# A change to a kernel

A Trainium2 kernel in Tile for eight cores. Each change is traced through the code before it is run; then its result is given, and at the end why.

## The inputs

From the reference program:

~~~python
kernel_name = 'mk_seq_preln_d1_jaxref_r4_37a244'
_drawn_inputs = setup_float32
def setup_float32(seed: int=0):
    np.random.seed(seed)
    _w = jnp.asarray
    def _L0_attn_setup():
        import jax, jax.numpy as jnp
        import numpy as np
        EPS = 1e-06
        def _feature_map(x):
            return jax.nn.elu(x) + 1.0
        key = jax.random.key(0)
        ks = jax.random.split(key, 4)
        B, L, C = (4, 2048, 256)
        s = 1.0 / np.sqrt(C)
        x = jax.random.normal(ks[0], (B, L, C), dtype=jnp.float32)
        Wq = jax.random.normal(ks[1], (C, C), dtype=jnp.float32) * s
        Wk = jax.random.normal(ks[2], (C, C), dtype=jnp.float32) * s
        Wv = jax.random.normal(ks[3], (C, C), dtype=jnp.float32) * s
        bq = jnp.zeros((C,), jnp.float32)
        bk = jnp.zeros((C,), jnp.float32)
        bv = jnp.zeros((C,), jnp.float32)
        return {'x': x, 'Wq': Wq, 'bq': bq, 'Wk': Wk, 'bk': bk, 'Wv': Wv, 'bv': bv}
    _L0_attn_in = _L0_attn_setup()
    def _L0_ffn_setup():
        import jax, jax.numpy as jnp
        import numpy as np
        D_MODEL = 256
        NUM_EXPERTS = 8
        HIDDEN = 1024
        TOP_K = 2
        key = jax.random.key(0)
        ks = jax.random.split(key, 6)
        x = jax.random.normal(ks[0], (2, 256, D_MODEL), dtype=jnp.float32)
        gate_w = jax.random.normal(ks[1], (NUM_EXPERTS, D_MODEL), dtype=jnp.float32) * (1.0 / np.sqrt(D_MODEL))
        w1 = jax.random.normal(ks[2], (NUM_EXPERTS, HIDDEN, D_MODEL), dtype=jnp.float32) * (1.0 / np.sqrt(D_MODEL))
        b1 = jax.random.normal(ks[3], (NUM_EXPERTS, HIDDEN), dtype=jnp.float32) * 0.01
        w2 = jax.random.normal(ks[4], (NUM_EXPERTS, D_MODEL, HIDDEN), dtype=jnp.float32) * (1.0 / np.sqrt(HIDDEN))
        b2 = jax.random.normal(ks[5], (NUM_EXPERTS, D_MODEL), dtype=jnp.float32) * 0.01
        return {'x': x, 'gate_w': gate_w, 'w1': w1, 'b1': b1, 'w2': w2, 'b2': b2}
    _L0_ffn_in = _L0_ffn_setup()
    _d = {'L0_attn_x': _L0_attn_in['x'], 'L0_attn_Wq': _L0_attn_in['Wq'], 'L0_attn_bq': _L0_attn_in['bq'], 'L0_attn_Wk': _L0_attn_in['Wk'], 'L0_attn_bk': _L0_attn_in['bk'], 'L0_attn_Wv': _L0_attn_in['Wv'], 'L0_attn_bv': _L0_attn_in['bv'], 'L0_ffn_gate_w': _L0_ffn_in['gate_w'], 'L0_ffn_w1': _L0_ffn_in['w1'], 'L0_ffn_b1': _L0_ffn_in['b1'], 'L0_ffn_w2': _L0_ffn_in['w2'], 'L0_ffn_b2': _L0_ffn_in['b2']}
    _x0 = _d['L0_attn_x']
    _d['L0_attn_x'] = jax.random.normal(jax.random.fold_in(jax.random.key(0), 1), (1, 4096, 256), dtype=_x0.dtype)
    del _x0
    return _d
def setup_float32(seed=0):
    import zlib
    import numpy as np
    out = dict(_drawn_inputs(seed))
    spreads = {'L0_attn_bq': (0.0, 0.8), 'L0_attn_bk': (0.0, 0.8), 'L0_attn_bv': (0.0, 0.1)}
    factors = {'L0_attn_Wq': 2.801, 'L0_ffn_b1': 8.0, 'L0_ffn_b2': 8.0}
    for name, (base, spread) in spreads.items():
        noise = np.random.default_rng([zlib.crc32(name.encode()), seed]).standard_normal(out[name].shape)
        drawn = base * np.exp(spread * noise) if base else spread * noise
        out[name] = jnp.asarray(drawn.astype(out[name].dtype))
    for name, factor in factors.items():
        out[name] = (out[name] * factor).astype(out[name].dtype)
    return out
def setup_inputs():
    return {k: jnp.asarray(v).astype(jnp.bfloat16) for k, v in setup_float32(0).items()}
~~~

## The kernel

This version passes the check below.

~~~python
import ml_dtypes
import numpy as np
from concourse import mybir
import concourse.bass as bass
from concourse.libnrt import PhysicalAddress, get_dma_mask_from_physical, logical_to_physical_core_id
BF = mybir.dt.bfloat16
F16 = mybir.dt.float16
F32 = mybir.dt.float32
I32 = mybir.dt.int32
U32 = mybir.dt.uint32
ACT = mybir.ActivationFunctionType
ALU = mybir.AluOpType
ET = mybir.EngineType
AX = mybir.AxisListType
G8 = [list(range(8))]
NE = 8
def input_shard_spec():
    c = ("core_a", "core_b", "hbm")
    return {
        "L0_attn_x": (None, c, None),
        "L0_ffn_w1": (c, None, None),
        "L0_ffn_w2": (c, None, None),
    }
def kernel(tc, ins, outs):
    nc = tc.nc
    x = ins["L0_attn_x"]
    out = outs[0]
    with (
        tc.sbuf_pool(name="cst", bufs=1) as cp,
        tc.sbuf_pool(name="ovl", bufs=1) as op,
        tc.psum_pool(name="gen", bufs=6) as gp,
        tc.psum_pool(name="acc", bufs=1) as qp,
    ):
        def bank(dt=F32):
            t = gp.tile([128, 512 if dt == F32 else 1024], dt, name="bank", tag="bank")
            return t
        top = [0]
        def early(name, shape, dt):
            n = 4 if dt == F32 else 2
            for d in shape[1:]:
                n *= d
            t = op.tile(shape, dt, name=name, offset=top[0])
            top[0] += (n + 31) // 32 * 32
            assert top[0] <= 32768
            return t
        RB = 65536
        RC = RB + 16384
        manual = tc.manual_schedule()
        manual.__enter__()
        xs = early("xs", [128, 4, 256], BF)
        wkv = early("wkv", [128, 2, 512], BF)
        w1s = op.tile([128, 8, 256], BF, name="w1s", offset=RB)
        wq = early("wq", [128, 2, 256], BF)
        rows = cp.tile([96, 128], BF, name="rows")
        w2s = op.tile([128, 2, 1024], BF, name="w2s", offset=RB + 4096)
        bkv = cp.tile([128, 512], BF, name="bkv")
        bqr = cp.tile([128, 256], BF, name="bqr")
        two = cp.tile([128, 128], BF, name="two")
        ones = cp.tile([128, 128], BF, name="ones")
        nc.vector.memset(ones[:], 1.0)
        nc.vector.memset(bkv[:], 0.0)
        nc.vector.memset(bkv[0:2, 0:256], 1.0)
        nc.gpsimd.memset(bqr[:], 0.0)
        nc.gpsimd.memset(bqr[0:2, :], 1.0)
        nc.vector.memset(two[:], 0.0)
        nc.vector.memset(two[0:2, :], 1.0)
        xv = x[0].rearrange("(p i) d -> p i d", p=128)
        w1v = ins["L0_ffn_w1"][0].rearrange("(n p) d -> p n d", p=128)
        for i in range(4):
            (nc.scalar if i == 3 else nc.sync).dma_start(out=xs[:, i, :], in_=xv[:, i, :])
        nc.scalar.preload_act_table_set("natural_log_exp_and_others")
        nc.scalar.dma_start(out=bkv[0:1, 0:256], in_=ins["L0_attn_bk"][:].unsqueeze(0))
        nc.scalar.dma_start(out=bkv[0:1, 256:512], in_=ins["L0_attn_bv"][:].unsqueeze(0))
        nc.sync.dma_start(out=wkv[:, :, 0:256], in_=ins["L0_attn_Wk"].rearrange("(k p) c -> p k c", p=128))
        nc.sync.dma_start(out=w1s[:, 0:1, :], in_=w1v[:, 0:1, :])
        nc.sync.dma_start(out=wkv[:, :, 256:512], in_=ins["L0_attn_Wv"].rearrange("(k p) c -> p k c", p=128))
        nc.sync.dma_start(out=wq[:], in_=ins["L0_attn_Wq"].rearrange("(k p) c -> p k c", p=128))
        nc.sync.dma_start(out=bqr[0:1, :], in_=ins["L0_attn_bq"][:].unsqueeze(0))
        nc.sync.dma_start(out=w2s[:], in_=ins["L0_ffn_w2"][0].rearrange("(m p) h -> p m h", p=128))
        nc.sync.dma_start(out=w1s[:, 1:8, :], in_=w1v[:, 1:8, :])
        nc.sync.dma_start(out=rows[80:96, :], in_=ins["L0_ffn_gate_w"].rearrange("e (j p) -> (e j) p", p=128))
        nc.sync.dma_start(out=rows[0:64, :], in_=ins["L0_ffn_b1"].rearrange("e (j p) -> (e j) p", p=128))
        nc.sync.dma_start(out=rows[64:80, :], in_=ins["L0_ffn_b2"].rearrange("e (j p) -> (e j) p", p=128))
        one = ones[:]
        eps = cp.tile([128, 1], F32, name="eps")
        nc.vector.memset(eps[:], 1e-5)
        neg1 = cp.tile([128, 1], F32, name="neg1")
        nc.vector.memset(neg1[:], -1.0)
        dif = cp.tile([128, 128], F32, name="dif")
        nc.gpsimd.iota(dif[:], [[1, 128]], base=0, channel_multiplier=-1, allow_small_or_imprecise_dtypes=True)
        ident = cp.tile([128, 128], BF, name="ident")
        nc.vector.tensor_scalar(out=ident[:], in0=dif[:], scalar1=0.0, scalar2=None, op0=ALU.is_equal)
        vaug = early("vaug", [128, 4, 8, 33], BF)
        epr = cp.tile([128, 8, 33], BF, name="epr")
        hi = float(np.asarray(1e-6 / 128, dtype=ml_dtypes.bfloat16))
        nc.gpsimd.memset(epr[:], 0.0)
        nc.gpsimd.memset(epr[0:64, :, 32:33], hi)
        nc.gpsimd.memset(epr[64:128, :, 32:33], (1e-6 - 64 * hi) / 64)
        hdif = cp.tile([128, 4], F32, name="hdif")
        nc.gpsimd.iota(hdif[:], [[-32, 4]], base=0, channel_multiplier=1, allow_small_or_imprecise_dtypes=True)
        iota8 = cp.tile([128, 8], F32, name="iota8")
        nc.gpsimd.iota(iota8[:], [[1, 8]], base=0, channel_multiplier=0, allow_small_or_imprecise_dtypes=True)
        iota1 = cp.tile([128, 512], F16, name="iota1")
        nc.gpsimd.iota(iota1[:], [[1, 512]], base=1, channel_multiplier=0, allow_small_or_imprecise_dtypes=True)
        sid = cp.tile([128, 8], F32, name="sid")
        nc.gpsimd.iota(sid[:], [[128, 8]], base=0, channel_multiplier=1, allow_small_or_imprecise_dtypes=True)
        pm = [op.tile([128, 4, 512], BF, name=f"pm{e}", offset=32768 + 4096 * e) for e in range(NE)]
        def clear(*es):
            for e in es:
                nc.gpsimd.memset(pm[e][:].rearrange("p i c -> p (i c)").bitcast(F32), 0.0)
        clear(0, 1, 2, 3)
        pmx = cp.tile([128, 4, 1536], BF, name="pmx")
        cum = cp.tile([128, 9], F32, name="cum")
        nc.gpsimd.memset(cum[:, 0:1], 0.0)
        zer = cp.tile([128, 8], F32, name="zer")
        wte = cp.tile([128, 4, 10], BF, name="wte")
        nc.gpsimd.iota(wte[:, :, 8], [[0, 4]], base=1, channel_multiplier=1, allow_small_or_imprecise_dtypes=True)
        nc.gpsimd.iota(wte[:, :, 9], [[128, 4]], base=0, channel_multiplier=0, allow_small_or_imprecise_dtypes=True)
        nc.gpsimd.memset(zer[:], 0.0)
        ypair = qp.tile([128, 2, 512], F32, name="ypair")
        ypsum = [ypair[:, m, :] for m in range(2)]
        wide = ones[:].unsqueeze(1).to_broadcast([128, 4, 128])
        for u in range(7):
            nc.tensor.matmul(ypsum[u % 2][:].rearrange("p (a c) -> p a c", a=4), lhsT=one, rhs=wide, start=True, stop=True)
        def rstd(out, tmp, var):
            nc.scalar.activation(out=tmp, in_=var, func=ACT.Ln, bias=eps[:])
            nc.scalar.activation(out=out, in_=tmp, func=ACT.Exp, scale=-0.5)
        st = cp.tile([128, 4, 6], F32, name="st")
        mv = cp.tile([128, 4, 2], F32, name="mv")
        lnv = cp.tile([128, 4], F32, name="lnv")
        rs = cp.tile([128, 4], F32, name="rs")
        xn = early("xn", [128, 4, 256], BF)
        xnt = early("xnt", [128, 2, 512], BF)
        tbs = [bank(BF) for _ in range(2)]
        kps = [bank() for _ in range(2)]
        vps = [bank() for _ in range(2)]
        sqx = cp.tile([128, 256], F32, name="sqx")
        sx = cp.tile([128, 2], F32, name="sx")
        mx2 = cp.tile([128, 1], F32, name="mx2")
        for c, f in enumerate((ACT.Copy, ACT.Square)):
            nc.scalar.activation(out=sqx[:], in_=xs[:, 3, :], func=f, accum_out=sx[:, c:c + 1])
        for i in range(2):
            nc.vector.bn_stats(out=st[:, i, :], in_=xs[:, i, :])
        for i in range(2):
            nc.vector.bn_aggr(out=mv[:, i, :], in_=st[:, i, :])
        nc.vector.scalar_tensor_tensor(out=mx2[:], in0=sx[:, 0:1], scalar=1.0 / 65536.0, in1=sx[:, 0:1], op0=ALU.mult, op1=ALU.mult)
        nc.vector.bn_stats(out=st[:, 2, :], in_=xs[:, 2, :])
        nc.vector.scalar_tensor_tensor(out=mv[:, 3, 1:2], in0=sx[:, 1:2], scalar=1.0 / 256.0, in1=mx2[:], op0=ALU.mult, op1=ALU.subtract)
        nc.vector.bn_aggr(out=mv[:, 2, :], in_=st[:, 2, :])
        nc.vector.tensor_scalar(out=mv[:, 3, 0:1], in0=sx[:, 0:1], scalar1=1.0 / 256.0, scalar2=None, op0=ALU.mult)
        pieces = [(0, 1), (1, 2), (2, 4), (4, 6), (6, 8)]
        w1o = [op.tile([128, 2, hi - lo, 128], BF, name=f"w1o{lo}", offset=RB + 8192 + 512 * lo) for lo, hi in pieces]
        w2o = op.tile([128, 2048], BF, name="w2o", offset=RB + 12288)
        rstd(rs[:, 0:2], lnv[:, 0:2], mv[:, 0:2, 1])
        def bias(ts, b, c):
            nc.tensor.matmul(ts[b][:].rearrange("p (i c) -> p i c", i=2), lhsT=two[:], rhs=bkv[:, c:c + 256].unsqueeze(1).to_broadcast([128, 2, 256]), start=True, stop=False, skip_group_check=True)
        def project(ts, b, c):
            for u in range(2):
                for k in range(2):
                    nc.tensor.matmul(ts[b][:, u * 256:(u + 1) * 256], lhsT=xnt[:, k, b * 256 + u * 128:b * 256 + (u + 1) * 128], rhs=wkv[:, k, c:c + 256], start=False, stop=(k == 1), skip_group_check=True)
        def turn_xn(b):
            for u in range(2):
                for k in range(2):
                    nc.tensor.transpose(tbs[b][:, k * 256 + u * 128:k * 256 + u * 128 + 128], xn[:, 2 * b + u, k * 128:(k + 1) * 128], ident[:])
        bias(kps, 0, 0)
        bias(kps, 1, 0)
        rstd(rs[:, 2:4], lnv[:, 2:4], mv[:, 2:4, 1])
        ex = [early(f"ex{b}", [128, 512], BF) for b in range(2)]
        kf = early("kf", [128, 4, 256], BF)
        for i in range(4):
            nc.vector.tensor_scalar(out=xn[:, i, :], in0=xs[:, i, :], scalar1=mv[:, i, 0:1], scalar2=rs[:, i:i + 1], op0=ALU.subtract, op1=ALU.mult)
        for k in range(2):
            nc.tensor.transpose(tbs[0][:, k * 128:(k + 1) * 128], xn[:, 0, k * 128:(k + 1) * 128], ident[:])
        for k in range(2):
            nc.tensor.matmul(ypsum[1][:, k * 128:(k + 1) * 128], lhsT=xn[:, 1, k * 128:(k + 1) * 128], rhs=ident[:], start=True, stop=True)
        bias(vps, 0, 256)
        for k in range(2):
            nc.tensor.matmul(ypsum[0][:, k * 128:(k + 1) * 128], lhsT=w1s[:, 0, k * 128:(k + 1) * 128], rhs=ident[:], start=True, stop=True)
        turn_xn(1)
        bias(vps, 1, 256)
        for u, src in enumerate((tbs[0], ypsum[1])):
            nc.scalar.activation(out=xnt[:, :, u * 128:(u + 1) * 128], in_=src[:, 0:256].rearrange("p (k t) -> p k t", k=2), func=ACT.Copy)
        nc.vector.tensor_copy(out=xnt[:, :, 256:512], in_=tbs[1][:, 0:512].rearrange("p (k t) -> p k t", k=2))
        nc.vector.tensor_copy(out=w1o[0][:].rearrange("p k j t -> p (k j t)"), in_=ypsum[0][:, 0:256])
        upper = cp.tile([128, 128], BF, name="upper")
        nc.vector.tensor_scalar(out=upper[:], in0=dif[:], scalar1=0.0, scalar2=None, op0=ALU.is_gt)
        nc.vector.memset(vaug[:, :, :, 32:33], 1.0)
        hge = cp.tile([128, 4], F32, name="hge")
        nc.vector.tensor_scalar(out=hge[:], in0=hdif[:], scalar1=0.0, scalar2=None, op0=ALU.is_ge)
        hmask = cp.tile([128, 4], F32, name="hmask")
        nc.vector.scalar_tensor_tensor(out=hmask[:], in0=hdif[:], scalar=32.0, in1=hge[:], op0=ALU.is_lt, op1=ALU.mult)
        kvg = early("kvg", [128, 8, 66], F32)
        w1g = [cp.tile([128, 8, 256 * (hi - lo)], BF, name=f"w1g{lo}") for lo, hi in pieces]
        w2g = [cp.tile([128, 8, 1024], BF, name=f"w2g{b}") for b in range(2)]
        coll = tc.collective(replica_groups=G8, shared_outs=[kvg[:], *[w[:] for w in w1g + w2g]], sems=8)
        cc = coll.__enter__()
        incs = {}
        def send(n, dst, src):
            incs[n] = (cc.sems[n], cc.remote_dma_broadcast_einops(dst, src, remote_sem=cc.sems[n], repeat="R p f -> S p R f"), dst)
        def recv(n):
            sem, inc, dst = incs[n]
            cc.wait_inc(sem, inc, acquire=[dst])
        send(1, w1g[0][:], w1o[0][:].rearrange("p k j t -> p (k j t)"))
        clear(4, 5)
        for ts, c in ((kps, 0), (vps, 256)):
            for b in range(2):
                project(ts, b, c)
        for b in range(2):
            nc.scalar.activation(out=ex[b][:], in_=kps[b][:], func=ACT.Exp, bias=neg1[:])
            nc.vector.scalar_tensor_tensor(out=kf[:, 2 * b:2 * b + 2, :].rearrange("p i c -> p (i c)"), in0=ex[b][:], scalar=1.0, in1=kps[b][:], op0=ALU.min, op1=ALU.max)
        for b in range(2):
            nc.scalar.activation(out=vaug[:, 2 * b:2 * b + 2, :, 0:32], in_=vps[b][:].rearrange("p (i h c) -> p i h c", i=2, h=8), func=ACT.Copy)
        qf = [early(f"qf{h}", [128, 512], BF) for h in range(2)]
        exq = [early(f"exq{hh}", [128, 512], BF) for hh in range(2)]
        qps = []
        def query(hh):
            ps = bank()
            qps.append(ps)
            nc.tensor.matmul(ps[:].rearrange("p (a c) -> p a c", a=4), lhsT=bqr[:, hh * 128:(hh + 1) * 128], rhs=wide, start=True, stop=False)
            for k in range(2):
                nc.tensor.matmul(ps[:], lhsT=wq[:, k, hh * 128:(hh + 1) * 128], rhs=xnt[:, k, :], start=False, stop=(k == 1))
            nc.scalar.activation(out=exq[hh][:], in_=ps[:], func=ACT.Exp, bias=neg1[:])
        query(0)
        kvp = ypsum[1]
        for i in range(4):
            for hh in range(2):
                nc.tensor.matmul(kvp[:, hh * 256:hh * 256 + 132], lhsT=kf[:, i, hh * 128:(hh + 1) * 128], rhs=vaug[:, i, 4 * hh:4 * hh + 4, :].rearrange("p h c -> p (h c)"), start=(i == 0 and hh == 0), stop=(i == 3), skip_group_check=True)
        query(1)
        kvc = cp.tile([128, 2, 33], F32, name="kvc")
        kvv = kvp[:].rearrange("p (h c) -> p h c", h=2)
        for b in range(4):
            nc.vector.tensor_copy(out=kvc[32 * b:32 * b + 32, :, :], in_=kvv[32 * b:32 * b + 32, :, 33 * b:33 * b + 33])
        send(0, kvg[:], kvc[:].rearrange("p h c -> p (h c)"))
        def turn_w1(q, copy):
            lo, hi = pieces[q]
            n = hi - lo
            ps = bank(BF)
            for k in range(2):
                for j in range(n):
                    c = (k * n + j) * 128
                    nc.tensor.transpose(ps[:, c:c + 128], w1s[:, lo + j, k * 128:(k + 1) * 128], ident[:])
            flat = w1o[q][:].rearrange("p k j t -> p (k j t)")
            copy(flat, ps[:, 0:256 * n])
            send(1 + q, w1g[q][:], flat)
        def act_copy(out, in_):
            nc.scalar.activation(out=out, in_=in_, func=ACT.Copy)
        def dve_copy(out, in_):
            nc.vector.tensor_copy(out=out, in_=in_)
        nc.vector.scalar_tensor_tensor(out=qf[0][:], in0=exq[0][:], scalar=1.0, in1=qps[0][:], op0=ALU.min, op1=ALU.max)
        turn_w1(1, dve_copy)
        turn_w1(2, dve_copy)
        nc.vector.scalar_tensor_tensor(out=qf[1][:], in0=exq[1][:], scalar=1.0, in1=qps[1][:], op0=ALU.min, op1=ALU.max)
        turn_w1(3, act_copy)
        turn_w1(4, act_copy)
        ps = bank(BF)
        nc.tensor.transpose(ps[:, 0:96], rows[:], ident[0:96, 0:96])
        smf = cp.tile([128, 96], F32, name="smf")
        gt = cp.tile([128, 2, 8], BF, name="gt")
        nc.vector.tensor_copy(out=gt[:], in_=ps[:, 80:96].rearrange("p (e k) -> p k e", k=2))
        nc.scalar.activation(out=smf[:], in_=ps[:, 0:96], func=ACT.Copy)
        def turn_w2(q, n):
            ps = bank(BF)
            for j in range(n):
                for m in range(2):
                    c = j * 256 + m * 128
                    nc.tensor.transpose(ps[:, c:c + 128], w2s[:, m, (2 * q + j) * 128:(2 * q + j + 1) * 128], ident[:])
            return ps[:, 0:256 * n]
        tb = bank(BF)
        for i in range(4):
            for k in range(2):
                nc.tensor.transpose(tb[:, k * 512 + i * 128:k * 512 + i * 128 + 128], xs[:, i, k * 128:(k + 1) * 128], ident[:])
        xt = early("xt", [128, 2, 512], BF)
        act_copy(xt[:].rearrange("p k t -> p (k t)"), tb[:])
        t1 = turn_w2(0, 4)
        sgp = bank()
        for k in range(2):
            nc.tensor.matmul(sgp[:, 0:8], lhsT=one, rhs=gt[:, k, :], start=(k == 0), stop=(k == 1))
        sgn = cp.tile([128, 8], F32, name="sgn")
        gc = cp.tile([128, 2, 8], F32, name="gc")
        gs = cp.tile([128, 2, 2, 8], BF, name="gs")
        nc.scalar.activation(out=sgn[:], in_=sgp[:, 0:8], func=ACT.Copy, scale=-1.0 / 256.0)
        act_copy(w2o[:, 0:1024], t1)
        nc.gpsimd.tensor_tensor(out=gc[:], in0=gt[:], in1=sgn[:].unsqueeze(1).to_broadcast([128, 2, 8]), op=ALU.add)
        nc.gpsimd.tensor_copy(out=gs[:, 0, :, :], in_=gc[:])
        nc.gpsimd.tensor_tensor(out=gs[:, 1, :, :], in0=gc[:], in1=gs[:, 0, :, :], op=ALU.subtract)
        send(6, w2g[0][:], w2o[:, 0:1024])
        aps = [bank() for _ in range(4)]
        for ps in aps:
            nc.tensor.matmul(ps[:, 0:264], lhsT=one, rhs=epr[:].rearrange("p h c -> p (h c)"), start=True, stop=False, skip_group_check=True)
        recv(0)
        gps = ypsum
        kvs = cp.tile([128, 66], F32, name="kvs")
        nc.vector.tensor_reduce(out=kvs[:], in_=kvg[:].rearrange("p r c -> p c r"), axis=AX.X, op=ALU.add)
        bd = cp.tile([128, 2, 4, 33], BF, name="bd")
        nc.vector.tensor_tensor(
            out=bd[:],
            in0=kvs[:].rearrange("p (h c) -> p h c", h=2).unsqueeze(2).to_broadcast([128, 2, 4, 33]),
            in1=hmask[:].unsqueeze(1).unsqueeze(3).to_broadcast([128, 2, 4, 33]),
            op=ALU.mult,
        )
        attn = early("attn", [128, 4, 256], BF)
        x1 = cp.tile([128, 4, 256], F32, name="x1")
        rden = cp.tile([128, 4, 8], F32, name="rden")
        at = early("at", [128, 2, 512], BF)
        st2 = cp.tile([128, 4, 6], F32, name="st2")
        mv2 = cp.tile([128, 4, 2], F32, name="mv2")
        mx = cp.tile([128, 4, 8], F32, name="mx")
        ix = cp.tile([128, 4, 8], U32, name="ix")
        def attend(i):
            for hh in range(2):
                nc.tensor.matmul(aps[i][:, hh * 132:(hh + 1) * 132], lhsT=qf[hh][:, i * 128:(i + 1) * 128], rhs=bd[:, hh, :, :].rearrange("p b c -> p (b c)"), start=False, stop=True, skip_group_check=True)
        def invert(i):
            den = aps[i][:, 0:264].rearrange("p (h c) -> p h c", c=33)[:, :, 32]
            if i < 2:
                nc.vector.reciprocal(out=rden[:, i, :], in_=den)
            else:
                nc.scalar.activation(out=rden[:, i, :], in_=den, func=ACT.Ln)
        def normal(i):
            pv = aps[i][:, 0:264].rearrange("p (h c) -> p h c", c=33)
            nc.vector.tensor_tensor(out=attn[:, i, :].rearrange("p (h c) -> p h c", c=32), in0=pv[:, :, 0:32], in1=rden[:, i, :].unsqueeze(2).to_broadcast([128, 8, 32]), op=ALU.mult)
            if i == 3:
                nc.vector.bn_stats(out=st2[:, 0, :], in_=x1[:, 0, :])
            (nc.vector if i == 3 else nc.gpsimd).tensor_tensor(out=x1[:, i, :], in0=xs[:, i, :], in1=attn[:, i, :], op=ALU.add)
        def stats2(i):
            nc.vector.bn_stats(out=st2[:, i, :], in_=x1[:, i, :])
            nc.vector.bn_aggr(out=mv2[:, i, :], in_=st2[:, i, :])
        sq = cp.tile([128, 256], F32, name="sq")
        sums = cp.tile([128, 2, 2], F32, name="sums")
        m2 = cp.tile([128, 2], F32, name="m2")
        def sums2(i):
            nc.scalar.activation(out=sq[:], in_=x1[:, i, :], func=ACT.Copy, accum_out=sums[:, 0, i - 2:i - 1])
            nc.scalar.activation(out=sq[:], in_=x1[:, i, :], func=ACT.Square, accum_out=sums[:, 1, i - 2:i - 1])
        def gate(i):
            tb = bank(BF)
            for k in range(2):
                nc.tensor.transpose(tb[:, k * 128:k * 128 + 128], attn[:, i, k * 128:(k + 1) * 128], ident[:])
            nc.scalar.activation(out=at[:, :, i * 128:(i + 1) * 128], in_=tb[:, 0:256].rearrange("p (k t) -> p k t", k=2), func=ACT.Copy)
        def gate1(i):
            for k in range(2):
                for c in range(2):
                    nc.tensor.matmul(gps[i // 2][:, (i % 2) * 8:(i % 2) * 8 + 8], lhsT=at[:, k, i * 128:(i + 1) * 128], rhs=gs[:, c, k, :], start=False, stop=(k == 1 and c == 1), skip_group_check=True)
        def top2(b):
            for u in range(2):
                nc.vector.max(out=mx[:, 2 * b + u, :], in_=gps[b][:, u * 8:(u + 1) * 8])
            for u in range(2):
                nc.vector.max_index(out=ix[:, 2 * b + u, :], in_max=mx[:, 2 * b + u, :], in_values=gps[b][:, u * 8:(u + 1) * 8])
        for i in range(4):
            attend(i)
        def gate0():
            for i in range(4):
                for k in range(2):
                    for c in range(2):
                        nc.tensor.matmul(gps[i // 2][:, (i % 2) * 8:(i % 2 + 1) * 8], lhsT=xt[:, k, i * 128:(i + 1) * 128], rhs=gs[:, c, k, :], start=(i % 2 == 0 and k == 0 and c == 0), stop=False, skip_group_check=True)
        scratch = bank()
        def fill(n):
            for _ in range(n):
                nc.tensor.matmul(scratch[:].rearrange("p (a c) -> p a c", a=4), lhsT=one, rhs=wide, start=True, stop=True)
        for i in range(4):
            invert(i)
        nc.scalar.activation(out=rden[:, 2:4, :], in_=rden[:, 2:4, :], func=ACT.Exp, scale=-1.0)
        for i in range(4):
            normal(i)
        clear(6, 7)
        nc.gpsimd.memset(pmx[:, 0:2, 0:1024].bitcast(F32), 0.0)
        gate(0)
        gate0()
        gate(1)
        gate(2)
        gate1(0)
        gate(3)
        gate1(1)
        fill(1)
        gate1(2)
        gate1(3)
        sums2(3)
        sums2(2)
        nc.vector.bn_aggr(out=mv2[:, 0, :], in_=st2[:, 0, :])
        top2(0)
        top2(1)
        sel = cp.tile([128, 4, 2, 8], BF, name="sel")
        nc.vector.tensor_tensor(out=sel[:], in0=iota8[:].unsqueeze(1).unsqueeze(1).to_broadcast([128, 4, 2, 8]), in1=ix[:, :, 0:2].unsqueeze(3).to_broadcast([128, 4, 2, 8]), op=ALU.is_equal)
        ss = cp.tile([128, 4, 8], BF, name="ss")
        nc.vector.tensor_tensor(out=ss[:], in0=sel[:, :, 0, :], in1=sel[:, :, 1, :], op=ALU.add)
        fill(4)
        rk = bank()
        nc.tensor.matmul(rk[:, 0:32], lhsT=upper[:], rhs=ss[:].rearrange("p i e -> p (i e)"), start=True, stop=False, skip_group_check=True)
        for i in range(4):
            hi = 6 if i < 2 else 5
            nc.tensor.matmul(rk[:, (i + 1) * 8:hi * 8].rearrange("p (i e) -> p i e", e=8), lhsT=one, rhs=ss[:, i:i + 1, :].to_broadcast([128, hi - 1 - i, 8]), start=False, stop=(i == 3), skip_group_check=True)
        t2 = [turn_w2(2, 2), turn_w2(3, 2)]
        scratch = bank()
        fill(5)
        stats2(1)
        dl = cp.tile([128, 4], F32, name="dl")
        lnv2 = cp.tile([128, 4], F32, name="lnv2")
        rs2 = cp.tile([128, 4], F32, name="rs2")
        rsel = cp.tile([128, 4, 8], F32, name="rsel")
        nc.vector.scalar_tensor_tensor(out=m2[:], in0=sums[:, 0, :], scalar=1.0 / 65536.0, in1=sums[:, 0, :], op0=ALU.mult, op1=ALU.mult)
        nc.vector.tensor_scalar(out=mv2[:, 2:4, 0], in0=sums[:, 0, :], scalar1=1.0 / 256.0, scalar2=None, op0=ALU.mult)
        nc.vector.scalar_tensor_tensor(out=rsel[:], in0=rk[:, 0:32].rearrange("p (i e) -> p i e", e=8), scalar=1.0, in1=ss[:], op0=ALU.add, op1=ALU.mult)
        nc.vector.scalar_tensor_tensor(out=mv2[:, 2:4, 1], in0=sums[:, 1, :], scalar=1.0 / 256.0, in1=m2[:], op0=ALU.mult, op1=ALU.subtract)
        nc.vector.tensor_tensor_scan(out=cum[:, 1:9], data0=rk[:, 32:40], data1=zer[:], initial=0.0, op0=ALU.add, op1=ALU.add)
        cnt = cp.tile([128, 24], I32, name="cnt")
        nc.vector.tensor_scalar(out=cnt[:, 0:16], in0=rk[:, 32:48], scalar1=1.0, scalar2=None, op0=ALU.max)
        nc.vector.tensor_copy(out=cnt[:, 16:24], in_=cum[:, 0:8])
        rstd(rs2[:], lnv2[:], mv2[:, :, 1])
        xn2 = [cp.tile([128, 256], BF, name=f"xn2_{i}") for i in range(4)]
        nmr = cp.tile([128, 4], F32, name="nmr")
        dls = cp.tile([128, 4], F32, name="dls")
        e21 = cp.tile([128, 4], F32, name="e21")
        def onehot0(i):
            w = 128 * (i + 1)
            nc.vector.tensor_scalar(out=pm[0][:, i, 0:w], in0=iota1[:, 0:w], scalar1=rsel[:, i, 0:1], scalar2=None, op0=ALU.is_equal)
        onehot0(0)
        onehot0(1)
        nc.vector.scalar_tensor_tensor(out=nmr[:], in0=mv2[:, :, 0], scalar=-1.0, in1=rs2[:], op0=ALU.mult, op1=ALU.mult)
        for i in range(2):
            nc.scalar.activation(out=xn2[i][:], in_=x1[:, i, :], func=ACT.Identity, bias=nmr[:, i:i + 1], scale=rs2[:, i:i + 1])
        act_copy(w2o[:, 1024:1536], t2[0])
        onehot0(2)
        onehot0(3)
        for i in (2, 3):
            nc.vector.tensor_scalar(out=xn2[i][:], in0=x1[:, i, :], scalar1=mv2[:, i, 0:1], scalar2=rs2[:, i:i + 1], op0=ALU.subtract, op1=ALU.mult)
        engs = (ET.PE, ET.Activation, ET.DVE)
        eng = {ET.PE: nc.tensor, ET.Activation: nc.scalar, ET.DVE: nc.vector}
        why = "counts are sums of 512 zeros and ones"
        sr = {}
        _, ns = nc.values_load_multi_w_load_instructions(cnt[0:1, 0:16], engines=engs, min_val=1, max_val=512, skip_runtime_bounds_check_because=why)
        for en in engs:
            for g in range(2 if en == ET.Activation else 4):
                for e in range(4 * g, 4 * g + 4):
                    sr[en, e] = eng[en].shape_register(e)
                eng[en].move_shape([sr[en, e] for e in range(4 * g, 4 * g + 4)], [[(1, ns[e])] for e in range(4 * g, 4 * g + 4)])
        _, offr = nc.values_load_multi_w_load_instructions(cnt[0:1, 16:24], engines=(ET.Activation, ET.DVE, ET.Pool), min_val=0, max_val=1024, skip_runtime_bounds_check_because=why)
        def pe(ap, e):
            return ap.shape_from_register(sr[ET.PE, e])
        def ac(ap, e):
            return ap.shape_from_register(sr[ET.Activation, e])
        def dv(ap, e):
            return ap.shape_from_register(sr[ET.DVE, e])
        for q in range(5):
            recv(1 + q)
        def onehot(e):
            for i in range(4 if e else 0):
                u = e if i > 1 else 8 + e
                nc.vector.tensor_scalar(out=dv(pm[e][:, i, :], u), in0=dv(iota1[:], u), scalar1=rsel[:, i, e:e + 1], scalar2=None, op0=ALU.is_equal)
            nc.gpsimd.tensor_copy(out=pmx[:, 0:2, bass.ds(offr[e], 256)], in_=pm[e][:, 0:2, 0:256])
            nc.gpsimd.tensor_copy(out=pmx[:, 2:4, bass.ds(offr[e], 512)], in_=pm[e][:, 2:4, :])
        xg = cp.tile([128, NE, 2, 512], BF, name="xg")
        hs = [op.tile([128, 8, 512], BF, name=f"h{e}", offset=8192 * e if e < 6 else RC + 8192 * (e - 6)) for e in range(NE)]
        def gather(e):
            for m in range(2):
                ps = ypsum[m]
                for i in (2, 3, 0, 1):
                    u = e if i > 1 else 8 + e
                    nc.tensor.matmul(pe(ps[:], u), lhsT=xn2[i][:, m * 128:(m + 1) * 128], rhs=pe(pm[e][:, i, :], u), start=(i == 2), stop=(i == 1), skip_group_check=True)
                if not e:
                    nc.scalar.activation(out=ac(xg[:, e, m, :], e), in_=ac(ps[:], e), func=ACT.Copy)
            if e:
                nc.scalar.activation(out=ac(xg[:, e, :, :], 8 + e), in_=ac(ypair[:], 8 + e), func=ACT.Copy)
        def layer1(e):
            h = hs[e]
            for j in range(8):
                if j == 4 and e == 0:
                    gather(1)
                ps = bank()
                for k in range(2):
                    q = (0, 1, 2, 2, 3, 3, 4, 4)[j]
                    lo, hi = pieces[q]
                    c = (k * (hi - lo) + j - lo) * 128
                    nc.tensor.matmul(pe(ps[:], e), lhsT=w1g[q][:, e, c:c + 128], rhs=pe(xg[:, e, k, :], e), start=(k == 0), stop=(k == 1))
                b = smf[:, e * 8 + j:e * 8 + j + 1]
                if j in ((0, 1, 3, 5, 7) if e < 6 else (0, 2, 4, 6)):
                    nc.scalar.activation(out=ac(h[:, j, :], e), in_=ac(ps[:], e), func=ACT.Relu, bias=b)
                else:
                    nc.vector.tensor_scalar(out=dv(h[:, j, :], e), in0=dv(ps[:], e), scalar1=b, scalar2=0.0, op0=ALU.add, op1=ALU.max)
        wt = cp.tile([128, 4, 2], F32, name="wt")
        dn = cp.tile([128, 4], F32, name="dn")
        wa = cp.tile([128, 2, 4, 8], F32, name="wa")
        ge = cp.tile([128, 2, 8, 8], F32, name="ge")
        own = cp.tile([128, 8, 8], F32, name="own")
        def weigh():
            nc.vector.tensor_tensor(out=dl[:], in0=mx[:, :, 1], in1=mx[:, :, 0], op=ALU.subtract)
            nc.vector.tensor_tensor(out=dls[:], in0=dl[:], in1=rs2[:], op=ALU.mult)
            nc.scalar.activation(out=e21[:], in_=dls[:], func=ACT.Exp)
            for c in range(2):
                nc.vector.tensor_tensor(out=ge[:, c, :, :], in0=sid[:].unsqueeze(2).to_broadcast([128, 8, 8]), in1=cum[:, c:c + 8].unsqueeze(1).to_broadcast([128, 8, 8]), op=ALU.is_ge)
        def weigh2():
            nc.vector.tensor_scalar(out=dn[:], in0=e21[:], scalar1=1.0, scalar2=None, op0=ALU.add)
            nc.vector.reciprocal(out=wt[:, :, 0], in_=dn[:])
            nc.vector.tensor_tensor(out=wt[:, :, 1], in0=e21[:], in1=wt[:, :, 0], op=ALU.mult)
        def weigh3():
            for c in range(2):
                nc.vector.tensor_tensor(out=wa[:, c, :, :], in0=sel[:, :, c, :], in1=wt[:, :, c:c + 1].to_broadcast([128, 4, 8]), op=ALU.mult)
            nc.vector.tensor_tensor(out=wte[:, :, 0:8], in0=wa[:, 0, :, :], in1=wa[:, 1, :, :], op=ALU.add)
            nc.vector.tensor_tensor(out=own[:], in0=ge[:, 0, :, :], in1=ge[:, 1, :, :], op=ALU.subtract)
        onehot(0)
        gather(0)
        act_copy(w2o[:, 1536:2048], t2[1])
        for g in range(2, 4):
            es = range(4 * g, 4 * g + 4)
            for e in es:
                sr[ET.Activation, e] = nc.scalar.shape_register(e)
            nc.scalar.move_shape([sr[ET.Activation, e] for e in es], [[(1, ns[e - 8]), (512, 2)] for e in es])
        send(7, w2g[1][:], w2o[:, 1024:2048])
        onehot(1)
        for e in range(NE):
            if e + 2 < NE:
                onehot(e + 2)
            layer1(e)
            if e in (1, 2, 3):
                (weigh, weigh2, weigh3)[e - 1]()
            if e + 2 < NE:
                gather(e + 2)
        recv(6)
        recv(7)
        coll.__exit__(None, None, None)
        ys = [op.tile([128, 1536], BF, name=f"ys{m}", offset=RB + 8192 + 3072 * m) for m in range(2)]
        pwt = op.tile([128, 8, 512], BF, name="pwt", offset=RB)
        wsl = cp.tile([128, 8], F32, name="wsl")
        tid = cp.tile([128, 8], F32, name="tid")
        wsm = cp.tile([128, 8, 8], F32, name="wsm")
        yb = [ypsum, [bank(), bank()]]
        nc.scalar.activation(out=yb[1][0][:].rearrange("p (a c) -> p a c", a=4), in_=wide, func=ACT.Copy)
        nc.vector.memset(yb[1][1][:], 0.0)
        every = [op.tile([128, 7, 256], BF, name=f"every{b}", offset=8192 * (b + 1)) for b in range(4)]
        wps = bank()
        order = [1, 2, 3, 4, 5, 6, 7, 0]
        for n, e in enumerate(order):
            for m in range(2):
                for j in range(8):
                    c = (j % 4) * 256 + m * 128
                    nc.tensor.matmul(pe(yb[n % 2][m][:], e), lhsT=w2g[j // 4][:, e, c:c + 128], rhs=pe(hs[e][:, j, :], e), start=(j == 0), stop=(j == 7))
                    if n in (2, 3):
                        t, i = divmod((n - 2) * 16 + m * 8 + j, 4)
                        nc.tensor.matmul(wps[:, t * 10:t * 10 + 10], lhsT=pmx[:, i, t * 128:(t + 1) * 128], rhs=wte[:, i, :], start=(t == 0 and i == 0), stop=(i == 3), skip_group_check=True)
                b = smf[:, 64 + e * 2 + m:65 + e * 2 + m]
                dst = ys[m][:, bass.ds(offr[e], 512)] if e else dv(ys[m][:, 0:512], 0)
                src = yb[n % 2][m][:] if e else dv(yb[n % 2][m][:], 0)
                if m == (1 if n == 6 else 0) and n < 7 or n in (4, 5):
                    nc.scalar.activation(out=dst, in_=src, func=ACT.Identity, bias=b)
                else:
                    nc.vector.tensor_scalar(out=dst, in0=src, scalar1=b, scalar2=None, op0=ALU.add)
            if n == 3:
                pw = wps[:, 0:80].rearrange("p (s e) -> p s e", e=10)
                nc.vector.tensor_reduce(out=tid[:], in_=pw[:, :, 8:10], axis=AX.X, op=ALU.add)
                nc.vector.tensor_tensor(out=wsm[:], in0=pw[:, :, 0:8], in1=own[:], op=ALU.mult)
                nc.vector.tensor_reduce(out=wsl[:], in_=wsm[:], axis=AX.X, op=ALU.add)
            for q in {3: range(3), 4: (3, 4), 7: (5, 6, 7)}.get(n, ()):
                nc.vector.tensor_scalar(out=pwt[:, q, :], in0=iota1[:], scalar1=tid[:, q:q + 1], scalar2=wsl[:, q:q + 1], op0=ALU.is_equal, op1=ALU.mult)
        yn = op.tile([128, 2, 8, 128], BF, name="yn", offset=40960)
        for m in range(2):
            for g in range(2):
                ps = bank(BF)
                for u in range(4):
                    nc.tensor.transpose(ps[:, u * 128:(u + 1) * 128], ys[m][:, (4 * g + u) * 128:(4 * g + u + 1) * 128], ident[:])
                (dve_copy if m else act_copy)(yn[:, m, 4 * g:4 * g + 4, :], ps[:, 0:512].rearrange("p (s t) -> p s t", s=4))
        res = [cp.tile([128, 256], BF, name=f"res{i}") for i in range(4)]
        for m in range(2):
            for s in range(8):
                nc.tensor.matmul(ypsum[m][:, 0:128], lhsT=pwt[:, s, 0:128], rhs=yn[:, m, s, :], start=(s == 0), stop=(s == 7))
            nc.vector.tensor_tensor(out=res[0][:, m * 128:(m + 1) * 128], in0=x1[:, 0, m * 128:(m + 1) * 128], in1=ypsum[m][:, 0:128], op=ALU.add)
        ob = [None] + [bank() for _ in range(3)]
        for i in range(1, 4):
            for s in range(8):
                nc.tensor.matmul(ob[i][:, 0:256].rearrange("p (m d) -> p m d", m=2), lhsT=pwt[:, s, i * 128:(i + 1) * 128], rhs=yn[:, :, s, :], start=(s == 0), stop=(s == 7))
            nc.vector.tensor_tensor(out=res[i][:], in0=x1[:, i, :], in1=ob[i][:, 0:256], op=ALU.add)
        manual.__exit__(None, None, None)
        def home(arm):
            lg, node = arm.logical, arm.node_id_4
            to = logical_to_physical_core_id(lg - lg % 8, node, trn_type="TRN2")
            return lg % 8, PhysicalAddress.from_phys(to, node_id=node), to
        def mask(lg, node):
            a = logical_to_physical_core_id(lg, node, trn_type="TRN2")
            b = logical_to_physical_core_id(lg - lg % 8, node, trn_type="TRN2")
            return get_dma_mask_from_physical(a, b)
        with tc.collective(replica_groups=G8, shared_outs=[w[:] for w in every], sems=4) as cc:
            ov = out[0].rearrange("(r p i) d -> p r i d", r=8, p=128)
            for arm in tc.SwitchCoreId([ET.Pool, ET.SP], n=512):
                r, pa, to = home(arm)
                if r:
                    for i in range(4):
                        cc.remote_dma(every[i][:, r - 1, :], res[i][:], remote_sem=cc.sems[i], pid=pa.pnc, routing_id=pa.rid, dma_engine_mask=mask(arm.logical, arm.node_id_4))
                else:
                    cc.wait_entry_barrier(synchronizes=[w[:] for w in every])
                    total = sum(mask(arm.logical + q, arm.node_id_4).bit_count() for q in range(1, 8))
                    for i in range(4):
                        cc.wait_inc(cc.sems[i], total, acquire=[every[i][:]])
                    for i in range(5):
                        if i < 4:
                            nc.sync.dma_start(out=ov[:, 0, i, :], in_=res[i][:])
                        if i:
                            nc.sync.dma_start(out=ov[:, 1:8, i - 1, :], in_=every[i - 1][:])
~~~

## The check

Each version is built for the chip and then run in the instruction-level simulator with its race detector on. The run must end, and the outputs must be finite and agree with the reference within bounds. A version can fail by a data race, a semaphore race, a deadlock, NaN or inf, wrong values, a read of memory that it has not written, or a refusal by the build. The simulator fills memory that was never written with NaN and refuses most reads of bytes that still belong to an earlier tile. Tile gives a tile its slot at its first write; tiles of one tag take their slots in the order in which the code first writes them, while other ready work may be reordered; a deadlock over slots is found when the kernel is built.

## Change 1, to the kernel above

~~~diff
--- before.py
+++ after.py
@@ -117,8 +117,8 @@
         nc.gpsimd.iota(wte[:, :, 8], [[0, 4]], base=1, channel_multiplier=1, allow_small_or_imprecise_dtypes=True)
         nc.gpsimd.iota(wte[:, :, 9], [[128, 4]], base=0, channel_multiplier=0, allow_small_or_imprecise_dtypes=True)
         nc.gpsimd.memset(zer[:], 0.0)
-        ypair = qp.tile([128, 2, 512], F32, name="ypair")
-        ypsum = [ypair[:, m, :] for m in range(2)]
+        ypair = qp.tile([128, 2, 512], F32, name="ypair", offset=0)
+        ypsum = [qp.tile([128, 512], F32, name=f"ypsum{m}", offset=2048 * m) for m in range(2)]
         wide = ones[:].unsqueeze(1).to_broadcast([128, 4, 128])
         for u in range(7):
             nc.tensor.matmul(ypsum[u % 2][:].rearrange("p (a c) -> p a c", a=4), lhsT=one, rhs=wide, start=True, stop=True)
@@ -450,7 +450,7 @@
         hs = [op.tile([128, 8, 512], BF, name=f"h{e}", offset=8192 * e if e < 6 else RC + 8192 * (e - 6)) for e in range(NE)]
         def gather(e):
             for m in range(2):
-                ps = ypsum[m]
+                ps = ypair[:, m, :] if e else ypsum[m]
                 for i in (2, 3, 0, 1):
                     u = e if i > 1 else 8 + e
                     nc.tensor.matmul(pe(ps[:], u), lhsT=xn2[i][:, m * 128:(m + 1) * 128], rhs=pe(pm[e][:, i, :], u), start=(i == 2), stop=(i == 1), skip_group_check=True)
~~~

### Trace

1. The diff in order.
   - Hunk 1, first line: `ypair` in pool `qp` gains `offset=0`; [128, 2, 512] F32 is 4096 bytes per partition, two PSUM banks.
   - Hunk 1, second line: `ypsum` stops being two views of `ypair` and becomes two tiles, `ypsum0` at bytes 0..2047 and `ypsum1` at 2048..4095.
   - Hunk 2: `gather(e)` accumulates into `ypair[:, m, :]` for e of 1 or more, and into `ypsum[m]` for e = 0.

2. Space. The Trainium skill's PSUM page gives 8 banks of 2 KiB per partition. `gen` takes 6 banks. The extents in `qp` end at 4096 at most, whichever tile is taken, as the offsets overlap in the manner of pool `ovl`. That is 6 + 2 = 8, so nothing exceeds PSUM if offsets are honoured as `ovl` honours them.

3. Shapes and operands. `ypsum[u % 2][:].rearrange("p (a c) -> p a c", a=4)` takes a [128, 512] tile. `gps[i // 2][:, ...]`, `kvp[:, hh * 256:...]` and `yb[n % 2][m][:]` index a tile as they indexed a view. `ypair[:, m, :]` followed by `ps[:]` is a [128, 512] slice within one bank. The TensorE writes and ScalarE and VectorE reads stay legal for PSUM.

4. Who writes `ypair` before its first read, under that name? The read is `in_=ac(ypair[:], 8 + e)` under `if e:`. For e = 1 the matmuls write `pe(ps[:], u)` with `ps = ypair[:, m, :]`, m = 0 then 1, before it. The first matmul, i = 2, has `start=True` and u = e, width ns[1]; the read uses 8 + e, whose register is loaded as `[(1, ns[e - 8]), (512, 2)]`, so ns[1] columns of each half. The values are written under the right name; no stale-name read occurs here.

5. First writes. `ypsum[0]` and `ypsum[1]` are first written by the seven warm-up matmuls, u = 0 and u = 1. `ypair` has no write there now. Its first write is in `gather(1)`, reached from `layer1(0)` at `if j == 4 and e == 0`. So the slot for `ypair`, bytes 0..4095, is asked for long after both `ypsum` tiles hold those same bytes.

6. When do the `ypsum` tiles let go? After the warm-up they serve the transposes, `kvp`, `gps` and `gather(0)`. Then `yb = [ypsum, [bank(), bank()]]` has n = 0, e = 1 writing `yb[0][m]`, and n = 2, 4, 6 likewise. The last is `matmul(ypsum[m][:, 0:128], ...)` with the add into `res[0]` that reads it. A tile's release depends on all its accessors, so both release only after that final add.

7. Could a fixed offset simply allow both tiles to live at once? The passing uses in `ovl` give a comparison: `xs` at byte 0 has its last read in `normal(3)` before `hs[0]` at byte 0 is first written in `layer1(0)`; `pm[0]` and `pm[1]` under `hs[4]` are last read in `gather(1)` and `onehot(1)` before `layer1(4)`; `w1s` ends before `pwt`. Each is a handover from a finished tile to a new one. Here the lives interleave: `ypsum` (gather 0), `ypair` (gathers 1 to 7), `ypsum` again (second layer).

8. Following the wait. The first matmul of `gather(1)` needs `ypair`'s slot, which needs the release of `ypsum0` and `ypsum1`. That release needs the second-layer matmuls and the last add. The n = 0 matmul reads `hs[1]`, written by `layer1(1)` from `xg[:, 1]`, which the ScalarE copy fills from `ypair` after `gather(1)`. The code also sits inside `tc.manual_schedule()`, whose issue order puts `gather(1)` earlier on the TensorE queue. The release waits on an instruction that waits on the release: a closed cycle.

9. Had overlapping live tiles been admitted, the danger would move: the n = 0 `start=True` matmul on `ypsum[0]` would meet bytes last owned by `ypair`, and ownership would be contradicted at the next read. That outcome is subordinate to the cycle in step 8.

10. Weighing. Shapes, space and written bytes close. The cycle between `ypair`'s first write in `gather(1)` and the late accesses of `ypsum` holds on every schedule and is met while slots are given out at build. The forecast is a deadlock over slots; the less likely alternative is an ownership refusal if overlap is tolerated.

Verdict before the run: it deadlocks (chance of passing: 7 in 100).

### Result

The version deadlocked.

~~~text
concourse.bass_interp.DeadlockException: Deadlock detected!
Tile ypair_183 (needed by I-725, InstMatmult from kernel.py::456) is waiting for a slot of tag 'offset=0 bytes=4096 bufs=1 align_bytes=32' of pool 'acc' (bufs=1); live tiles on the bytes of that tag's free slots: ypsum0_184, ypsum1_185.
If tiles on the same bytes must be live at the same time, give one of them other bytes, for example with offset= or a larger ring window.
Core 0, ins I-726, InstMatmult from kernel.py::456 deadlocked waiting for instruction I-725, InstMatmult from kernel.py::456 to start in instruction I-726
Core 0, ins I-727, InstMatmult from kernel.py::456 deadlocked waiting for instruction I-726, InstMatmult from kernel.py::456 to start in instruction I-727
Core 0, ins I-732, InstMatmult from kernel.py::456 deadlocked waiting for instruction I-728, InstMatmult from kernels/tile_own_7
~~~

## Trying a fix

Step 8 already found this fault: I-725 at line 456 is the matmul making the first write of `ypair_183`, and the live `ypsum0_184` and `ypsum1_185` are kept for the second layer. The repair must end their lives at `gather(0)`.

~~~diff
--- before.py
+++ after.py
@@ -521,4 +521,7 @@
         tid = cp.tile([128, 8], F32, name="tid")
         wsm = cp.tile([128, 8, 8], F32, name="wsm")
+        ypsum = [qp.tile([128, 512], F32, name=f"yacc{m}", offset=2048 * m) for m in range(2)]
+        for m in range(2):
+            nc.vector.memset(ypsum[m][:], 0.0)
         yb = [ypsum, [bank(), bank()]]
         nc.scalar.activation(out=yb[1][0][:].rearrange("p (a c) -> p a c", a=4), in_=wide, func=ACT.Copy)
~~~

Lives now hand over: `ypsum0` and `ypsum1` until `gather(0)`, `ypair` for gathers 1 to 7, then `yacc0` and `yacc1`. The space stays eight banks. The bias step reads all 512 columns while matmuls write only ns[e], so fresh tiles would expose unwritten columns; the two memsets cover them, as for `yb[1]`. The remaining risk is how reused offsets are tagged, which looks small. Chance of passing: 88 in 100.

The patched version passed the check.

The run confirms the handover from the first `ypsum` pair to `ypair` to `yacc0` and `yacc1`; the patched version was not run on a chip. It cures the fault and keeps the separate tiles. "must end their lives at `gather(0)`" is too strict: before the first write in `gather(1)` is enough. Given up: second-layer matmuls into `yacc` wait for VectorE's memsets, which could stand before `layer1(7)`. No run tested the memsets alone.

## Why change 1 failed

The rule, which the message gives, is that tiles on the same bytes must not need to be live together: a tile gets its bytes only after the last use of the tiles written there earlier. Before the change `ypsum` was two views of `ypair`. One tile held both banks from the warm-up to the last add, so the alternation between gathers and second layer needed ordered accesses but no handover of a slot.

On a chip. The build stops while the instructions are being ordered, so no program exists and nothing reaches a chip.

The trace in hindsight. Steps 5, 6 and 8 decided it: the late first write of `ypair`, the late last use of `ypsum`, and the cycle between them.

One statement in step 7 is loose, though true of the two tiles taken together: "`pm[0]` and `pm[1]` under `hs[4]` are last read in `gather(1)` and `onehot(1)` before `layer1(4)`". `pm[0]` is last read in `onehot(0)` and `gather(0)`, and only `pm[1]` in `onehot(1)` and `gather(1)`. All four come before `layer1(4)` in the code, so the comparison stands.

The doubt in step 9, whether overlapping live tiles would be admitted, is settled: the build does not admit them. The patched version passes on the same overlapping offsets, because each tile's life there ends before the next one's first write.

To carry over. When one tile with views is split into separate tiles at overlapping fixed offsets, list each tile's first write and last use: if an earlier tile is used again after the later one's first write, and that use depends on the later tile or is held behind that first write by the written order on the same engine, the later one can never get its slot.
